# A change to a kernel

A Trainium2 kernel in raw Bass for eight cores. Each change is traced through the code before it is run; then its result is given, and at the end why.

## The inputs

From the reference program:

~~~python
kernel_name = 'mk_seq_postln_d1_jaxref_1024_d17573'
def setup_inputs(seed: int = 0):
    np.random.seed(seed)
    _w = jnp.asarray
    def _L0_attn_setup():
        import math
        import jax, jax.numpy as jnp
        import numpy as np
        DIM = 1024
        HID = 2048
        QKD = 128
        GSZ = 256
        NUM_BUCKETS = 32
        MAX_DIST = 128
        def _rel_pos_bias(rel_emb):
            pos = jnp.arange(GSZ)
            n = -(pos[None, :] - pos[:, None])
            nb = NUM_BUCKETS // 2
            ret = (n < 0).astype(jnp.int32) * nb
            n = jnp.abs(n)
            max_exact = nb // 2
            is_small = n < max_exact
            val_large = max_exact + (jnp.log(jnp.maximum(n, 1).astype(jnp.float32) / max_exact) / math.log(MAX_DIST / max_exact) * (nb - max_exact)).astype(jnp.int32)
            val_large = jnp.minimum(val_large, nb - 1)
            bucket = ret + jnp.where(is_small, n, val_large)
            return rel_emb[bucket, 0] * QKD ** 0.5
        key = jax.random.key(seed)
        ks = jax.random.split(key, 10)
        return {'x': jax.random.normal(ks[0], (4, 4096, DIM), dtype=jnp.float32), 'norm_g': jnp.ones((DIM,), jnp.float32), 'norm_b': jnp.zeros((DIM,), jnp.float32), 'W_h': 0.02 * jax.random.normal(ks[1], (DIM, HID * 2), jnp.float32), 'b_h': jnp.zeros((HID * 2,), jnp.float32), 'W_qk': 0.02 * jax.random.normal(ks[2], (DIM, QKD), jnp.float32), 'b_qk': jnp.zeros((QKD,), jnp.float32), 'qk_gamma': 1.0 + 0.02 * jax.random.normal(ks[3], (4, QKD), jnp.float32), 'qk_beta': jnp.zeros((4, QKD), jnp.float32), 'rel_emb': 0.02 * jax.random.normal(ks[4], (NUM_BUCKETS, 1), jnp.float32), 'W_o': 0.02 * jax.random.normal(ks[5], (HID, DIM), jnp.float32), 'b_o': jnp.zeros((DIM,), jnp.float32)}
    _L0_attn_in = _L0_attn_setup()
    def _L0_ffn_setup():
        import jax, jax.numpy as jnp
        import numpy as np
        HIDDEN = 1024
        INTER = 4096
        key = jax.random.key(seed)
        k1, k2, k3, k4, k5 = jax.random.split(key, 5)
        hidden_states = jax.random.normal(k1, (4, 2048, HIDDEN), dtype=jnp.float32)
        W1 = jax.random.normal(k2, (HIDDEN, INTER), dtype=jnp.float32) * (1.0 / np.sqrt(HIDDEN))
        b1 = jax.random.normal(k3, (INTER,), dtype=jnp.float32) * 0.02
        W2 = jax.random.normal(k4, (INTER, HIDDEN), dtype=jnp.float32) * (1.0 / np.sqrt(INTER))
        b2 = jax.random.normal(k5, (HIDDEN,), dtype=jnp.float32) * 0.02
        return {'hidden_states': hidden_states, 'W1': W1, 'b1': b1, 'W2': W2, 'b2': b2}
    _L0_ffn_in = _L0_ffn_setup()
    _d = {
        "L0_attn_x": _L0_attn_in["x"],
        "L0_attn_norm_g": _L0_attn_in["norm_g"],
        "L0_attn_norm_b": _L0_attn_in["norm_b"],
        "L0_attn_W_h": _L0_attn_in["W_h"],
        "L0_attn_b_h": _L0_attn_in["b_h"],
        "L0_attn_W_qk": _L0_attn_in["W_qk"],
        "L0_attn_b_qk": _L0_attn_in["b_qk"],
        "L0_attn_qk_gamma": _L0_attn_in["qk_gamma"],
        "L0_attn_qk_beta": _L0_attn_in["qk_beta"],
        "L0_attn_rel_emb": _L0_attn_in["rel_emb"],
        "L0_attn_W_o": _L0_attn_in["W_o"],
        "L0_attn_b_o": _L0_attn_in["b_o"],
        "L0_ffn_W1": _L0_ffn_in["W1"],
        "L0_ffn_b1": _L0_ffn_in["b1"],
        "L0_ffn_W2": _L0_ffn_in["W2"],
        "L0_ffn_b2": _L0_ffn_in["b2"],
    }
    _x0 = _d["L0_attn_x"]
    _d["L0_attn_x"] = jax.random.normal(jax.random.fold_in(jax.random.key(seed), 1), (8, 4096, 1024), dtype=_x0.dtype)
    del _x0
    return _d
~~~

## The kernel

This version passes the check below. Parts that the changes do not touch are left out, as marked.

~~~python
import numpy as np
import ml_dtypes
import concourse.bass as bass
import concourse.mybir as mybir
from concourse.bass_utils import run_bass_kernel_spmd
F32 = mybir.dt.float32
BF16 = mybir.dt.bfloat16
AF = mybir.ActivationFunctionType
ALU = mybir.AluOpType
DM = 1024
HID = 2048
QKD = 128
GSZ = 256
NTOK = 4096
NBUCK = 32
MAXD = 128
EPS = 1e-5
NT = 32
NB = 8
NU = 128
LAG = 8
ORDER = (6, 7, 0, 1, 2, 3, 4, 5)
def tok_tile(t):
    return 4 * ORDER[t // 4] + t % 4
P_NG, P_NB, P_BQK, P_QG, P_QB, P_BG, P_B1, P_N = 0, 8, 16, 17, 21, 25, 41, 73
def unit(u):
    if u < 32:
        return u % 8, u // 8
    return u // 4, u % 4
def v_bank(u):
    return (4, 5, 0, 1, 2, 3)[u % 6] if u < 12 else 4 + u % 2
def bias_slot(u):
    return (2, 3, 4, 5, 6, 6, 7, 7)[u] if u < 8 else u
def linkv_at(u):
    if u < 16:
        return ()
    if u < 24:
        return (2 * u - 32, 2 * u - 31)
    return (u - LAG,)
def t_slot(t):
    if t < 8:
        return (0, 0, 1, 2, 3, 4, 5, 6)[t]
    if t < 12:
        return (16, 19, 22, 25)[t - 8]
    return 16 * (t // 4) - 22 + 4 * (t % 4)
def stat_slot(t):
    return (12, 15, 18)[t - 8] if t < 11 else t_slot(t - 1)
def aff_slot(b):
    return 16 * b - 4
def qk_slot(b):
    return (10, 14)[b] if b < 2 else 16 * b
def lkt_slot(b):
    return (13, 17)[b] if b < 2 else 16 * b + 4
def pieces_before(t):
    return min(24, max(0, (t - 8) * 24 // 23))
def tiles_at(u):
    return [t for t in range(8) if t_slot(t) == u]
def block_at(slot_of, u):
    for b in range(NB):
        if slot_of(b) == u:
            return b
    return None
def build_program():
    nc = bass.Bass("TRN2", target_bir_lowering=False, dynamic_dma_scratch_size=4096)
    def din(name, shape, dtype=F32):
        return nc.dram_tensor(name, shape, dtype, kind="ExternalInput").ap()
    def dtmp(name, shape, dtype):
        return nc.dram_tensor(name, shape, dtype, kind="Internal").ap()
    x_h = din("x", [NTOK, DM])
    prm_h = din("prm", [128, P_N + 64])
    bv_h = din("bv", [128, HID])
    bo_h = din("bo", [128, DM])
    b2_h = din("b2", [128, DM])
    wv0_h = din("wv0", [4, 128, 1024])
    wv_h = din("wv", [3, 128, 4096])
    wg_h = din("wg", [4, 128, 4096])
    wqk_h = din("wqk", [128, 1024])
    wo_h = din("wo", [2, 128, 8192])
    w1_h = din("w1", [8, 128, 4096])
    w2_h = din("w2", [2, 128, 16384])
    rel_h = din("relt", [128, 512])
    out_h = nc.dram_tensor("out", [NTOK, DM], F32, kind="ExternalOutput").ap()
    v_sp = dtmp("v_sp", [NT, 128, HID], BF16)
    hd_sp = dtmp("hd_sp", [NB, 128, 1536], BF16)
    x2_sp = dtmp("x2_sp", [NTOK, DM], F32)
    x2b_sp = dtmp("x2b_sp", [NTOK, DM], BF16)
    w2_sp = dtmp("w2_sp", [2, 128, 16384], BF16)
    base = (nc.sbuf_base + 63) // 64 * 64
    def at(name, off, cols, dtype):
        return nc.alloc_sbuf_tensor_at(name, [128, cols], dtype, offset=base + off)
    nfm = at("nfm", 0, 8 * 4096, BF16)
    w1 = at("w1s", 0, 8 * 4096, BF16)
    wg = at("wgs", 65536, 4 * 4096, BF16)
    w2a = at("w2a", 65536, 16384, BF16)
    wo = at("wos", 98304, 2 * 8192, BF16)
    h1 = at("h1", 98304, 32 * 512, BF16)
    o = 131072
    biasT = at("biasT", o + 256, 512, F32)
    prm = at("prms", o + 3072, P_N + 64, F32)
    ident = prm[:, P_N:P_N + 64].bitcast(BF16)
    gs = at("gs", o + 2624, 4, F32)
    bs = at("bs", o + 2656, 4, F32)
# ... lines 103 to 140 left out
    for i in range(8):
        if i == 6:
            pb.append(nc.alloc_psum_tensor("pb6", [128, 1024], BF16))
        else:
            pb.append(nc.alloc_psum_tensor(f"pb{i}", [128, 512], F32))
    pT = pb[6]
    pT7 = pb[7][:, 0:256].bitcast(BF16)
    def sem(name):
        return nc.alloc_semaphore(name)
    def sems(name, n):
        return [nc.alloc_semaphore(f"{name}{i}") for i in range(n)]
# ... lines 152 to 156 left out
    d_bv = sems("d_bv", 4)
    d_wg = sems("d_wg", 4)
    d_wo = sems("d_wo", 2)
    d_T = sems("d_T", 2)
# ... lines 161 to 173 left out
    d_out = sems("d_out", 4)
    names = ("s_init s_initp s_zero s_wca s_wcd s_wcq s_bn s_mv s_ve s_rs s_nm s_n0 s_T s_nfa s_nfd s_aff s_vmm s_vad s_vsi s_lkv s_qk s_qks "
             "s_lk s_hd s_lkT s_lkt "
             "s_lba s_lbd s_g s_gsi s_q s_gat s_sim s_sma s_att s_wo s_xb s_pre s_x2bf s_x2f s_x2b "
             "s_w1 s_h1 s_w2 s_pr3 s_no3").split()
    S = {n: sem(n) for n in names}
    def ring(t, n):
        return t % n, t // n
    def v_buffer(w):
        if w < 16:
            return vse[:, w * 512:(w + 1) * 512]
        i = ((w // 4 - 4) % 3) * 4 + w % 4
        return vst[:, i * 512:(i + 1) * 512]
    def v_stored(q):
        i, n = ring(q - 4, 3)
        return d_vst[i], 16 * (n + 1)
    def wt(eng, s, v):
        if v > 0:
            eng.wait_ge(S[s] if isinstance(s, str) else s, v)
    def bn_half(ve, src, k, h):
        c = (k % 4) * 12 + 6 * h
        wt(ve, "s_mv", k - 3)
        ve.bn_stats(bnst[:, c:c + 6], src[:, 512 * h:512 * h + 512]).then_inc(S["s_bn"], 1)
    def bn_whole(ve, k):
        c = (k % 4) * 12
        wt(ve, "s_bn", 2 * k + 2)
        if k < 2 * NT + 8:
            wt(ve, "s_nm", k - 7)
        else:
            wt(ve, "s_no3", 2 * (k - 2 * NT - 7))
        m = (k % 8) * 2
        ve.bn_aggr(mv[:, m:m + 2], bnst[:, c:c + 12]).then_inc(S["s_mv"], 1)
    def bn_stats(ve, src, k):
        bn_half(ve, src, k, 0)
        bn_half(ve, src, k, 1)
        bn_whole(ve, k)
    def add_eps(gp, k):
        j = k % 8
        wt(gp, "s_mv", k + 1)
        gp.tensor_scalar(veps[:, j:j + 1], mv[:, 2 * j + 1:2 * j + 2], EPS, None, ALU.add).then_inc(S["s_ve"], 1)
    def power(gp, k):
        j = k % 8
        wt(gp, "s_ve", k + 1)
        gp.tensor_tensor(rstd[:, j:j + 1], veps[:, j:j + 1], mhalf[:, 0:1], ALU.pow).then_inc(S["s_rs"], 1)
    def rs_chain(gp, k):
        add_eps(gp, k)
        power(gp, k)
    def shift(gp, k):
        j = k % 8
        wt(gp, "s_rs", k + 1)
        gp.tensor_scalar(nmr[:, j:j + 1], mv[:, 2 * j:2 * j + 1], rstd[:, j:j + 1], -1.0,
                         ALU.mult, ALU.mult).then_inc(S["s_nm"], 1)
    def nfm_tok(t, c):
        b, i = divmod(t, 4)
        o_ = b * 4096 + c * 512 + i * 128
        return nfm[:, o_:o_ + 128]
    def x_tile(t):
        if t < 8:
            return xs[:, t * 1024:(t + 1) * 1024]
        i = (t - 8) % 3
        return xt[:, i * 1024:(i + 1) * 1024]
    def x_landed(eng, t):
        if t < 8:
            eng.wait_ge(d_xs[t], 16)
        else:
            i, n = ring(t - 8, 3)
            eng.wait_ge(d_x[i], 16 * (n + 1))
    def n0_tile(t):
        if t < 8:
            return n0s[:, t * 1024:(t + 1) * 1024]
        return n0[:, (t % 2) * 1024:(t % 2 + 1) * 1024]
    def emit_sync(sy):
        def load_x_first(t):
            sy.dma_start(out=x_tile(t), in_=x_h[t * 128:(t + 1) * 128, :]).then_inc(d_xs[t], 16)
        def load_bv(s):
            sy.dma_start(out=bv[:, s * 512:(s + 1) * 512],
                         in_=bv_h[:, s * 512:(s + 1) * 512]).then_inc(d_bv[s], 16)
        def load_wv_first(c):
            sy.dma_start(out=wvf[:, c * 1024:(c + 1) * 1024],
                         in_=wv0_h[c, :, :]).then_inc(d_wvf[c], 16)
        load_x_first(0)
        load_x_first(1)
        sy.dma_start(out=prm[:], in_=prm_h[:, :]).then_inc(d_prm, 16)
        load_wv_first(0)
        load_wv_first(1)
        load_x_first(2)
        load_wv_first(2)
        load_wv_first(3)
        load_x_first(3)
        load_x_first(4)
        load_bv(0)
        for t in range(5, 8):
            load_x_first(t)
        load_bv(1)
        sy.dma_start(out=wqkf[:], in_=wqk_h[:, :]).then_inc(d_wqk, 16)
        load_bv(2)
        load_bv(3)
        def load_x(t):
            i, n = ring(t - 8, 3)
            if t >= 11:
                wt(sy, "s_n0", t - 2)
            sy.dma_start(out=xt[:, i * 1024:(i + 1) * 1024], in_=x_h[t * 128:(t + 1) * 128, :]).then_inc(d_x[i], 16)
        def columns(t):
            wt(sy, "s_n0", t + 1)
            if t == 8:
                wt(sy, "s_T", 8)
            b, i = divmod(t, 4)
            dst = nfm[:, b * 4096:(b + 1) * 4096].rearrange("p (c t) -> p c t", c=8)[:, :, i * 128:(i + 1) * 128]
            sy.dma_start_transpose(out=dst, in_=n0_tile(t)).then_inc(d_T[t % 2], 16)
        def store_v(q):
            wt(sy, "s_vsi", 4 * q + 4)
            if q < 4:
                src, landed = vse[:, q * 2048:(q + 1) * 2048], d_vse
            else:
                i = (q - 4) % 3
                src, landed = vst[:, i * 2048:(i + 1) * 2048], d_vst[i]
            if q < 8:
                s, t0 = q // 2, (q % 2) * 4
                dst = bass.AP(v_sp.tensor, t0 * 128 * HID + s * 512, [[HID, 128], [128 * HID, 4], [1, 512]])
            else:
                dst = v_sp[q, :, :]
            sy.dma_start(out=dst, in_=src).then_inc(landed, 16)
        def store_h(b):
            i, n = ring(b, 2)
            wt(sy, "s_hd", b + 1)
            sy.dma_start(out=hd_sp[b, :, :], in_=hst[:, i * 1536:(i + 1) * 1536]).then_inc(d_hst[i], 16)
# ... lines 300 to 303 left out
        for u in range(0, NU + 6):
            for t in range(8, NT):
                if t_slot(t) == u:
                    columns(t)
                    if t + 3 < NT:
# ... lines 309 to 323 left out
        def load_xr(t):
            i, n = ring(t, 4)
            if n:
                wt(sy, d_x2o[i], 16 * n)
            sy.dma_start(out=xr[:, i * 1024:(i + 1) * 1024], in_=x_h[tok_tile(t) * 128:(tok_tile(t) + 1) * 128, :]).then_inc(d_xr[i], 16)
        def load_heads(b):
            i, n = ring(b, 2)
            wt(sy, d_hst[i], 16 * (ORDER[b] // 2 + 1))
            sy.dma_start(out=hring[:, i * 1536:(i + 1) * 1536], in_=hd_sp[ORDER[b], :, :]).then_inc(d_hr[i], 16)
        wt(sy, "s_vmm", NU)
        wt(sy, "s_vad", NU)
        wt(sy, "s_lkv", NU)
# ... lines 336 to 342 left out
        def store_x2(t):
            i, n = ring(t, 4)
            wt(sy, "s_x2b", t + 1)
            sy.dma_start(out=x2_sp[t * 128:(t + 1) * 128, :], in_=xr[:, i * 1024:(i + 1) * 1024]).then_inc(d_x2o[i], 16)
        def store_x2bf(t):
            i, n = ring(t, 4)
            wt(sy, "s_x2bf", t + 1)
            sy.dma_start(out=x2b_sp[t * 128:(t + 1) * 128, :],
                         in_=x2bf[:, i * 1024:(i + 1) * 1024]).then_inc(d_xbo[i], 16)
        def load_xfm(b):
            i, n = ring(b, 2)
            for k in range(4):
                wt(sy, d_xbo[k], 16 * (b + 1))
            sy.dma_start_transpose(out=xfm[:, i * 4096:(i + 1) * 4096].rearrange("p (c t) -> p c t", c=8),
                                   in_=x2b_sp[b * 512:(b + 1) * 512, :]).then_inc(d_xfm[i], 16)
        def load_w2(part, h, j):
            dst, lo, n = ((w2a, 0, 16), (w2b, 16, 8), (w2c, 24, 8))[part]
            c = lo * 512 + j * 2048
            wt(sy, d_w2p[4 * h + c // 4096], 16 * 4)
            sy.dma_start(out=dst[:, h * n * 512 + j * 2048:h * n * 512 + (j + 1) * 2048],
                         in_=w2_sp[h, :, c:c + 2048]).then_inc(d_w2[2 * part + h], 16)
        for b in range(NB):
# ... lines 365 to 368 left out
            if b + 1 < NB:
# ... lines 370 to 372 left out
                if b + 2 < NB:
                    load_heads(b + 2)
            else:
                wt(sy, "s_gat", 16 * NB)
                load_xfm(0)
# ... lines 378 to 383 left out
                    load_w2(0, 0, t % 4)
        rest = [(0, 0, 3), (2, 0, 0), (2, 0, 1), (1, 0, 0), (1, 0, 1)]
        rest += [(0, 1, 0), (0, 1, 1), (0, 1, 2), (0, 1, 3), (2, 1, 0), (2, 1, 1), (1, 1, 0), (1, 1, 1)]
        for n, (part, h, j) in enumerate(rest):
            wt(sy, "s_w1", 2 * n)
            if (part, h, j) == (1, 0, 0):
                wt(sy, "s_wo", 8 * NB)
            load_w2(part, h, j)
        for b in range(NB):
            for t in range(4 * b, 4 * b + 4):
                i = t % 4
                if b == 0:
                    wt(sy, d_x2o[i], 16 * 8)
                else:
                    wt(sy, d_out[i], 16 * b)
                sy.dma_start(out=xr[:, i * 1024:(i + 1) * 1024], in_=x2_sp[t * 128:(t + 1) * 128, :]).then_inc(d_x2r[i], 16)
            if b + 2 < NB:
                wt(sy, "s_w1", 32 * b + 32)
                load_xfm(b + 2)
            for t in range(4 * b, 4 * b + 4):
                i = t % 4
                r = tok_tile(t) * 128
                if t == NT - 1:
                    for h in range(2):
                        wt(sy, "s_no3", 2 * t + h + 1)
                        sy.dma_start(out=out_h[r:r + 128, h * 512:(h + 1) * 512],
                                     in_=xr[:, i * 1024 + h * 512:i * 1024 + (h + 1) * 512]).then_inc(d_out[i], 16)
                else:
                    wt(sy, "s_no3", 2 * t + 2)
                    sy.dma_start(out=out_h[r:r + 128, :], in_=xr[:, i * 1024:(i + 1) * 1024]).then_inc(d_out[i], 16)
        for i in range(4):
            wt(sy, d_out[i], 16 * (8 + i // 3))
    def emit_gpsimd(gp):
        gp.memset(mhalf[:], -0.5).then_inc(S["s_initp"], 1)
        def load_wv(s):
            for c in (0, 2048):
                gp.dma_start(out=wv[:, s * 4096 + c:s * 4096 + c + 2048],
                             in_=wv_h[s - 1, :, c:c + 2048]).then_inc(d_wv[s], 16)
        wt(gp, "s_initp", 1)
        def norm0(t):
            j = t % 8
            if t not in (1, 4, 5, 6, 7):
                rs_chain(gp, t)
            x_landed(gp, t)
            shift(gp, t)
            if t in (0, 3, 4, 5, 6):
                add_eps(gp, t + 1)
            wt(gp, "s_nm", t + 1)
            if t >= 10:
                wt(gp, d_T[t % 2], 16 * ((t - 8) // 2))
            gp.tensor_scalar(n0_tile(t), x_tile(t), rstd[:, j:j + 1], nmr[:, j:j + 1],
                             ALU.mult, ALU.add).then_inc(S["s_n0"], 1)
            if t in (0, 3, 4, 5, 6):
                power(gp, t + 1)
        def head_lk(b):
            wt(gp, "s_qks", b + 1)
            wt(gp, "s_init", 1)
            wt(gp, "s_lkT", b)
            gp.tensor_scalar(lkfm[:], qkf[:], gs[:, 3:4], bs[:, 3:4], ALU.mult, ALU.add).then_inc(S["s_lk"], 1)
        def heads(b):
            i, n = ring(b, 2)
            if n:
                wt(gp, d_hst[i], 16 * n)
            for k, h in ((0, 0), (1, 2)):
                gp.tensor_scalar(hst[:, i * 1536 + k * 512:i * 1536 + (k + 1) * 512], qkf[:],
                                 gs[:, h:h + 1], bs[:, h:h + 1], ALU.mult, ALU.add)
            gp.tensor_scalar(hst[:, i * 1536 + 1024:i * 1536 + 1536], qkf[:],
                             gs[:, 1:2], bs[:, 1:2], ALU.mult, ALU.add).then_inc(S["s_hd"], 1)
        def load_wo(j, p):
            c = p * 1024
            gp.dma_start(out=wo[:, j * 8192 + c:j * 8192 + c + 1024],
                         in_=wo_h[j, :, c:c + 1024]).then_inc(d_wo[j], 16)
        for t in range(NT):
            norm0(t)
            if t in (3, 6, 7):
                load_wv((1, 0, 0, 2, 3)[t - 3])
            if t == 7:
                head_lk(0)
                heads(0)
            if t == 8:
                head_lk(1)
                heads(1)
            if t % 4 == 1 and t >= 13:
                head_lk(t // 4 - 1)
                heads(t // 4 - 1)
            for k in range(pieces_before(t), pieces_before(t + 1)):
                if k == 16:
                    wt(gp, "s_wca", 4)
                    wt(gp, "s_wcd", 4)
                if k < 16:
                    j, c = k // 4, (k % 4) * 1024
                    gp.dma_start(out=wg[:, j * 4096 + c:j * 4096 + c + 1024],
                                 in_=wg_h[j, :, c:c + 1024]).then_inc(d_wg[j], 16)
                else:
                    load_wo(0, k - 16)
        head_lk(7)
        heads(7)
        def load_w1(k, j):
            o_ = ORDER[k] * 4096 + j * 1024
            gp.dma_start(out=w1[:, o_:o_ + 1024], in_=w1_h[k, :, j * 1024:(j + 1) * 1024]).then_inc(d_w1[k], 16)
        def cast_w2(p):
            h, c = p // 16, (p % 16) * 1024
            gp.dma_start(out=w2_sp[h, :, c:c + 1024], in_=w2_h[h, :, c:c + 1024]).then_inc(d_w2p[p // 4], 16)
        for b in range(NB):
            for e in range(16):
                if b and e in (0, 4, 8, 12):
                    wt(gp, "s_g", 16 * b + e)
                    load_w1(b - 1, e // 4)
                if b == 0 and e < 8:
                    if e == 0:
                        wt(gp, "s_lkv", 16)
                        wt(gp, d_vse, 16 * 4)
                    wt(gp, "s_g", e)
                    load_wo(1, e)
                if e in ((10, 14), (2, 5, 7, 10, 14), ())[min(b, 1) + b // (NB - 1)]:
                    wt(gp, "s_g", 16 * b + e)
                    cast_w2((e - 10) // 4 if b == 0 else 5 * b - 3 + (2, 5, 7, 10, 14).index(e))
            for t in range(4 * b, 4 * b + 4):
                if b == NB - 1:
                    wt(gp, "s_g", 16 * NB)
                    load_w1(7, t % 4)
                rs_chain(gp, NT + t)
                i = t % 4
                if t >= 8:
                    wt(gp, "s_x2f", t - 7)
                shift(gp, NT + t)
                if t == 0:
                    gp.wait_ge(d_b2, 16)
                wt(gp, "s_x2f", t + 1)
                gp.tensor_tensor(xr[:, i * 1024:(i + 1) * 1024], xr[:, i * 1024:(i + 1) * 1024], b2[:],
                                 ALU.add).then_inc(S["s_x2b"], 1)
        for t in range(NT):
            rs_chain(gp, 2 * NT + t)
    def emit_tensor(te):
        def warm(n):
            wt(te, "s_zero", 1)
            for _ in range(n):
                te.matmul(pb[3][:], vst[:, 0:128], vst[:, 128:640], start=True, stop=True)
        def transposes(t):
            wt(te, "s_n0", t + 1)
            if t == 0:
                te.wait_ge(d_prm, 16)
            wt(te, "s_nfa", t)
            wt(te, "s_nfd", t)
            src = n0_tile(t)
            for c in range(8):
                dst = pT[:, c * 128:(c + 1) * 128] if c < 4 else pT7[:, (c - 4) * 128:(c - 3) * 128]
                mm = te.transpose(dst, src[:, c * 128:(c + 1) * 128], ident)
            mm.then_inc(S["s_T"], 1)
        def qk(b):
            wt(te, "s_wcq", 1)
            wt(te, "s_nfa", 8)
            wt(te, "s_nfd", 8)
            wt(te, "s_aff", b - 1)
            for c in range(8):
                o_ = b * 4096 + c * 512
                mm = te.matmul(pb[7][:], wqk[:, c * 128:(c + 1) * 128], nfm[:, o_:o_ + 512],
                               start=(c == 0), stop=(c == 7))
            mm.then_inc(S["s_qk"], 1)
        def lk_transpose(b):
            wt(te, "s_lk", b + 1)
            for i in range(4):
                mm = te.transpose(pT[:, i * 128:(i + 1) * 128], lkfm[:, i * 128:(i + 1) * 128], ident)
            mm.then_inc(S["s_lkT"], 1)
        def v_unit(u):
            t, s = unit(u)
            if t == 0:
                if s:
                    te.wait_ge(d_wv[s], 16 * 2)
            if s == 0:
                wt(te, "s_nfa", min(t + 1, 8))
                wt(te, "s_nfd", min(t + 1, 8))
                wt(te, "s_aff", t // 4 - 1)
            wt(te, "s_vad", max([p + 1 for p in range(u) if v_bank(p) == v_bank(u)], default=0))
            for c in range(8):
                if u == 0:
                    wt(te, "s_wca", min(c + 1, 4))
                    wt(te, "s_wcd", c - 3)
                mm = te.matmul(pb[v_bank(u)][:], nfm_tok(t, c), wv[:, s * 4096 + c * 512:s * 4096 + (c + 1) * 512],
                               start=(c == 0), stop=(c == 7))
            mm.then_inc(S["s_vmm"], 1)
        def linkv_unit(w):
            t, s = unit(w)
            wt(te, "s_vsi", w + 1)
            wt(te, "s_lkt", t // 4 + 1)
            l_ = (t // 4 % 2) * 512 + (t % 4) * 128
            te.matmul(pb[s][:], lktm[:, l_:l_ + 128], v_buffer(w),
                      start=(t == 0), stop=(t == NT - 1)).then_inc(S["s_lkv"], 1)
        def sim(k):
            b, g = divmod(k, 2)
            if b < 2:
                wt(te, "s_hd", ORDER[b] + 1)
            else:
                wt(te, d_hr[b % 2], 16 * (b // 2))
            if k == 0:
# ... lines 579 to 581 left out
            for j in range(2):
                kk = o_ + 512 + g * 256 + j * 128
                mm = te.matmul(pb[7][:, j * 256:(j + 1) * 256], hring[:, kk:kk + 128],
                               hring[:, o_ + g * 256:o_ + (g + 1) * 256],
                               start=(j == 0), stop=(j == 1), skip_group_check=True)
            mm.then_inc(S["s_sim"], 1)
        warm(18)
        for u in range(NU):
            for t in tiles_at(u):
                for b in range(NB):
                    if lkt_slot(b) < u and (t == 0 or lkt_slot(b) >= t_slot(t - 1)):
                        wt(te, "s_lkt", b + 1)
                    if qk_slot(b) < u and (t == 0 or qk_slot(b) >= t_slot(t - 1)):
                        wt(te, "s_qks", b + 1)
                transposes(t)
                if t < 2:
                    warm((8, 6)[t])
            if (b := block_at(qk_slot, u)) is not None:
                qk(b)
            if (b := block_at(lkt_slot, u)) is not None:
                wt(te, "s_nfa", 8)
                wt(te, "s_nfd", 8)
# ... lines 604 to 611 left out
        def gate_mm(b, e):
            n = 16 * b + e
            if b == 0 and e % 4 == 0:
                te.wait_ge(d_wg[e // 4], 16 * 4)
            wt(te, "s_gsi", n - 1)
            if n < 2:
                wt(te, "s_vad", NU - 1 + n)
            for c in range(8):
                w_ = (e // 4) * 4096 + c * 512 + (e % 4) * 128
                o_ = ORDER[b] * 4096 + c * 512
                mm = te.matmul(pb[4 + n % 2][:], wg[:, w_:w_ + 128], nfm[:, o_:o_ + 512],
                               start=(c == 0), stop=(c == 7))
            mm.then_inc(S["s_g"], 1)
        def quad_mm(b, e):
            n = 16 * b + e
# ... lines 627 to 638 left out
            for g in range(2):
                for j in range(2):
                    a_ = ((b + 1) % 2) * 1024 + g * 512 + j * 256
                    v_ = (2 * g + j) * 2048 + e * 128
                    mm = te.matmul(ps[:, g * 256:(g + 1) * 256], vb[:, v_:v_ + 128], attnT[:, a_:a_ + 256],
                                   start=False, stop=(j == 1), skip_group_check=True)
            mm.then_inc(S["s_q"], 1)
        def wo_mm(t, h):
            b, i = divmod(t, 4)
            if t == 0:
                te.wait_ge(d_wo[h], 16 * 8)
            wt(te, "s_pre", 2 * t + h - 1)
            for k in range(16):
                if i == 0 and h == 0:
                    wt(te, "s_gat", 16 * b + k + 1)
                mm = te.matmul(pb[2 + h][:], gated[:, k * 512 + i * 128:k * 512 + (i + 1) * 128],
                               wo[:, h * 8192 + k * 512:h * 8192 + (k + 1) * 512], start=(k == 0), stop=(k == 15))
            mm.then_inc(S["s_wo"], 1)
        for b in range(NB):
            lag = 2 if b == 0 else 1
            for e in range(16):
                gate_mm(b, e)
# ... lines 661 to 672 left out
        for b in range(NB):
            wt(te, d_xfm[b % 2], 16 * (b // 2 + 1))
            for ci in range(32):
# ... lines 676 to 678 left out
                if n < 2:
                    wt(te, "s_gsi", 16 * NB)
                wt(te, "s_h1", n - 1)
                for c in range(8):
                    w_ = ORDER[ci // 4] * 4096 + c * 512 + (ci % 4) * 128
                    x_ = (b % 2) * 4096 + c * 512
                    mm = te.matmul(pb[4 + n % 2][:], w1[:, w_:w_ + 128], xfm[:, x_:x_ + 512],
                                   start=(c == 0), stop=(c == 7))
                mm.then_inc(S["s_w1"], 1)
            for i in range(4):
                t = 4 * b + i
                for h in range(2):
                    if t == 0:
                        wt(te, "s_gat", 16 * NB)
                        wt(te, "s_pre", 2 * NT)
                    wt(te, "s_pr3", 2 * (t - 2) + h + 1)
                    ps = pb[(i % 2) * 2 + h]
                    for ci in range(32):
                        if t == 0 and ci in (0, 16, 24):
                            part = (0, 16, 24).index(ci)
                            te.wait_ge(d_w2[2 * part + h], 16 * (4, 2, 2)[part])
                        if i == 0 and h == 0:
                            wt(te, "s_h1", 32 * b + ci + 1)
                        if ci < 16:
                            w_ = w2a[:, h * 8192 + ci * 512:h * 8192 + (ci + 1) * 512]
                        elif ci < 24:
                            w_ = w2b[:, h * 4096 + (ci - 16) * 512:h * 4096 + (ci - 15) * 512]
                        else:
                            w_ = w2c[:, h * 4096 + (ci - 24) * 512:h * 4096 + (ci - 23) * 512]
                        mm = te.matmul(ps[:], h1[:, ci * 512 + i * 128:ci * 512 + (i + 1) * 128], w_,
                                       start=(ci == 0), stop=(ci == 31))
                    mm.then_inc(S["s_w2"], 1)
    def emit_scalar(sc):
        sc.wait_ge(S["s_initp"], 1)
        sc.activation(mhalf[:, 1:2], mhalf[:, 0:1], AF.Silu)
        def cast_wv(c):
            sc.wait_ge(d_wvf[c // 2], 16)
            sc.copy(wv[:, c * 512:(c + 1) * 512], wvf[:, c * 512:(c + 1) * 512]).then_inc(S["s_wca"], 1)
        sc.wait_ge(d_prm, 16)
        def nfm_evict(t):
            wt(sc, "s_T", t + 1)
            for c in range(4):
                a = sc.activation(nfm_tok(t, c), pT[:, c * 128:(c + 1) * 128], AF.Identity,
                                  bias=prm[:, P_NB + c:P_NB + c + 1], scale=prm[:, P_NG + c:P_NG + c + 1])
            a.then_inc(S["s_nfa"], 1)
        def v_silu(w):
            if w % 4 == 0 and w >= 28:
                sc.wait_ge(*v_stored(w // 4 - 3))
                wt(sc, "s_lkv", w - 8)
            wt(sc, "s_vad", w + 1)
            sc.activation(v_buffer(w), vtmp[:, (w % 3) * 512:(w % 3 + 1) * 512], AF.Silu).then_inc(S["s_vsi"], 1)
        for u in range(NU):
            for t in tiles_at(u):
                nfm_evict(t)
                if t < 2:
                    cast_wv(2 * t)
                    cast_wv(2 * t + 1)
            if u == 8:
                sc.wait_ge(d_wqk, 16)
                sc.copy(wqk[:], wqkf[:]).then_inc(S["s_wcq"], 1)
            if (b := block_at(qk_slot, u)) is not None:
                wt(sc, "s_qk", b + 1)
                wt(sc, "s_hd", b)
                sc.activation(qkf[:], pb[7][:], AF.Silu, bias=prm[:, P_BQK:P_BQK + 1]).then_inc(S["s_qks"], 1)
            for w in range(u + 1):
                if bias_slot(w) == u:
                    v_silu(w)
        def gate_silu(b, e):
            n = 16 * b + e
            wt(sc, "s_g", n + 1)
            wt(sc, "s_gat", n - 2)
            if n == 0:
                wt(sc, "s_vsi", NU)
            sc.activation(gate[:, (n % 3) * 512:(n % 3 + 1) * 512], pb[4 + n % 2][:], AF.Silu,
                          bias=prm[:, P_BG + e:P_BG + e + 1]).then_inc(S["s_gsi"], 1)
        def x2_f32(t):
            i, k = t % 4, (NT + t) % 8
            wt(sc, "s_nm", NT + t + 1)
            wt(sc, "s_x2bf", t + 1)
            sc.activation(xr[:, i * 1024:(i + 1) * 1024], xr[:, i * 1024:(i + 1) * 1024], AF.Identity,
                          bias=nmr[:, k:k + 1], scale=rstd[:, k:k + 1]).then_inc(S["s_x2f"], 1)
        for b in range(NB):
            for e in range(16):
                gate_silu(b, e)
                if b == 0 and e == 0:
                    wt(sc, "s_lkv", NU)
                    sc.wait_ge(*v_stored(30))
                    for s in range(2):
                        sc.copy(linkv[:, s * 512:(s + 1) * 512], pb[s][:]).then_inc(S["s_lba"], 1)
                if b and e == 2:
                    x2_f32(4 * b - 1)
            for i in range(4):
                if i:
                    x2_f32(4 * b + i - 1)
        for b in range(NB):
            for ci in range(32):
                n = 32 * b + ci
                if b == 0 and ci == 4:
                    x2_f32(NT - 1)
                wt(sc, "s_w1", n + 1)
                sc.activation(h1[:, ci * 512:(ci + 1) * 512], pb[4 + n % 2][:], AF.Relu,
                              bias=prm[:, P_B1 + ci:P_B1 + ci + 1]).then_inc(S["s_h1"], 1)
    def emit_vector(ve):
        def scale_heads():
            ve.wait_ge(d_prm, 16)
            for h, scl in ((0, 1.0 / GSZ), (1, 1.0 / NTOK), (2, 1.0), (3, 1.0)):
                ve.tensor_scalar(gs[:, h:h + 1], prm[:, P_QG + h:P_QG + h + 1], scl, None, ALU.mult)
                i_ = ve.tensor_scalar(bs[:, h:h + 1], prm[:, P_QB + h:P_QB + h + 1], scl, None, ALU.mult)
            i_.then_inc(S["s_init"], 1)
        def stats_a(t):
            x_landed(ve, t)
            bn_stats(ve, x_tile(t), t)
        def nfm_evict(t):
            wt(ve, "s_T", t + 1)
            for c in range(4, 8):
                a = ve.tensor_scalar(nfm_tok(t, c), pT7[:, (c - 4) * 128:(c - 3) * 128],
                                     prm[:, P_NG + c:P_NG + c + 1], prm[:, P_NB + c:P_NB + c + 1],
                                     ALU.mult, ALU.add)
            a.then_inc(S["s_nfd"], 1)
        def affine(b, half):
            for i in range(2):
                wt(ve, d_T[i], 16 * (2 * b - 2))
            for c in range(4 * half, 4 * half + 4):
                o_ = b * 4096 + c * 512
                a = ve.tensor_scalar(nfm[:, o_:o_ + 512], nfm[:, o_:o_ + 512],
                                     prm[:, P_NG + c:P_NG + c + 1], prm[:, P_NB + c:P_NB + c + 1],
                                     ALU.mult, ALU.add)
            if half:
                a.then_inc(S["s_aff"], 1)
        def attn(k):
            b, g = divmod(k, 2)
            wt(ve, "s_sim", k + 1)
            wt(ve, "s_att", k)
            if k == 0:
                wt(ve, "s_hd", 8)
                wt(ve, "s_init", 2)
            ve.tensor_tensor(sims[:], pb[7][:], biasT[:], ALU.add).then_inc(S["s_sma"], 1)
            wt(ve, "s_sma", k + 1)
            if b >= 2:
                wt(ve, "s_q", 16 * (b - 1))
            a_ = ((b + 1) % 2) * 1024 + g * 512
            ve.scalar_tensor_tensor(attnT[:, a_:a_ + 512], sims[:], 0.0, sims[:], ALU.max, ALU.mult).then_inc(S["s_att"], 1)
        def cast_wv(c):
            ve.wait_ge(d_wvf[c // 2], 16)
            ve.tensor_copy(wv[:, c * 512:(c + 1) * 512], wvf[:, c * 512:(c + 1) * 512]).then_inc(S["s_wcd"], 1)
        def v_bias(w):
            t, s = unit(w)
            if t == 0:
                ve.wait_ge(d_bv[s], 16)
            wt(ve, "s_vmm", w + 1)
            wt(ve, "s_vsi", w - 2)
            ve.tensor_tensor(vtmp[:, (w % 3) * 512:(w % 3 + 1) * 512], pb[v_bank(w)][:],
                             bv[:, s * 512:(s + 1) * 512], ALU.add).then_inc(S["s_vad"], 1)
        ve.memset(vst[:, 0:640], 0.0).then_inc(S["s_zero"], 1)
        stats_a(0)
        stats_a(1)
        scale_heads()
        for u in range(NU):
            for t in tiles_at(u):
                nfm_evict(t)
                if t == 0:
                    stats_a(2)
                if t == 1:
                    for c in range(4, 8):
                        cast_wv(c)
            if u < 5:
                stats_a(u + 3)
            for t in range(8, NT):
                if stat_slot(t) == u:
                    stats_a(t)
            for b in range(2, NB):
                if u in (aff_slot(b), aff_slot(b) + 1):
                    affine(b, u - aff_slot(b))
            if u == 40:
                ve.wait_ge(d_rel, 16)
                ve.tensor_scalar(biasT[:], biasT[:], float(QKD) ** 0.5, None, ALU.mult).then_inc(S["s_init"], 1)
            if (b := block_at(lkt_slot, u)) is not None:
                wt(ve, "s_lkT", b + 1)
                if b >= 2:
                    wt(ve, "s_lkv", max(w for w in range(NU) if unit(w)[0] // 4 == b - 2) + 1)
                ve.tensor_copy(lktm[:, (b % 2) * 512:(b % 2 + 1) * 512], pT[:, 0:512]).then_inc(S["s_lkt"], 1)
            if u in (123, 126):
                attn((u - 123) // 3)
            for w in range(u + 1):
                if bias_slot(w) == u:
                    v_bias(w)
        def product(b, e):
            n = 16 * b + e
            wt(ve, "s_q", n + 1)
            wt(ve, "s_gsi", n + 1)
            ve.tensor_tensor(gated[:, e * 512:(e + 1) * 512], pb[n % 2][:],
                             gate[:, (n % 3) * 512:(n % 3 + 1) * 512], ALU.mult).then_inc(S["s_gat"], 1)
        def x_plus(t):
            i, n = ring(t, 4)
            if t == 0:
                ve.wait_ge(d_bo, 16)
            ve.wait_ge(d_xr[i], 16 * (n + 1))
            ve.scalar_tensor_tensor(xr[:, i * 1024:(i + 1) * 1024], xr[:, i * 1024:(i + 1) * 1024], 2.0, bo[:],
                                    ALU.mult, ALU.add).then_inc(S["s_xb"], 1)
        def pre2(t, h):
            i = t % 4
            o_ = i * 1024 + h * 512
            wt(ve, "s_wo", 2 * t + h + 1)
            wt(ve, "s_xb", t + 1)
            ve.tensor_tensor(xr[:, o_:o_ + 512], pb[2 + h][:], xr[:, o_:o_ + 512], ALU.add).then_inc(S["s_pre"], 1)
        def x2_bf16(t):
            i, k = t % 4, (NT + t) % 8
            wt(ve, "s_rs", NT + t + 1)
            if t >= 4:
                wt(ve, d_xbo[i], 16 * (t // 4))
            if t == 0:
                ve.wait_ge(*v_stored(31))
                ve.wait_ge(*v_stored(29))
            ve.tensor_scalar(x2bf[:, i * 1024:(i + 1) * 1024], xr[:, i * 1024:(i + 1) * 1024],
                             mv[:, 2 * k:2 * k + 1], rstd[:, k:k + 1], ALU.subtract, ALU.mult).then_inc(S["s_x2bf"], 1)
# ... lines 894 to 936 left out
        def _(e):
            emit_sync(e)
        @block.gpsimd
        def _(e):
            emit_gpsimd(e)
        @block.tensor
        def _(e):
            emit_tensor(e)
        @block.scalar
        def _(e):
            emit_scalar(e)
        @block.vector
        def _(e):
            emit_vector(e)
    return nc
def _bucket(n):
    nb = NBUCK // 2
    exact = nb // 2
    ret = nb if n < 0 else 0
    a = abs(n)
    if a < exact:
        return ret + a
    num = np.log(np.float32(a) / np.float32(exact), dtype=np.float32)
    den = np.float32(np.log(MAXD / exact))
    return ret + min(exact + int(np.float32(num / den) * np.float32(nb - exact)), nb - 1)
def _rel_index():
    table = np.array([_bucket(n) for n in range(-255, 256)])
    p = np.arange(128)[:, None, None]
    c = np.arange(2)[None, :, None]
    i = np.arange(256)[None, None, :]
    return table[i - (128 * c + p) + 255].reshape(128, 512)
_PROG = []
def _chunked(w, cols):
    k, n = w.shape
    r = w.reshape(k // 128, 128, n // cols, cols).transpose(2, 1, 0, 3)
    return np.ascontiguousarray(r.reshape(n // cols, 128, (k // 128) * cols))
def kernel(**inputs):
    if not _PROG:
        _PROG.append(build_program())
    nc = _PROG[0]
# ... lines 977 to 988 left out
    base = {
        "prm": np.ascontiguousarray(prm),
        "bv": np.tile(bh[:HID], (128, 1)),
        "bo": np.tile(a["L0_attn_b_o"], (128, 1)),
        "b2": np.tile(a["L0_ffn_b2"], (128, 1)),
        "wv0": _chunked(wh[:, :512], 512).reshape(128, 4, 1024).transpose(1, 0, 2).copy(),
        "wv": _chunked(wh[:, 512:HID], 512),
        "wg": _chunked(wh[:, HID:], 512),
        "wqk": _chunked(a["L0_attn_W_qk"], 128)[0],
        "wo": _chunked(a["L0_attn_W_o"], 512),
# ... lines 999 to 1007 left out
~~~

## The check

Each version is built for the chip and then run in the instruction-level simulator with its race detector on. The run must end, and the outputs must be finite and agree with the reference within bounds. A version can fail by a data race, a semaphore race, a deadlock, NaN or inf, wrong values, a read of memory that it has not written, or a refusal by the build. The simulator fills memory that was never written with NaN and refuses most reads of bytes that still belong to an earlier tile. The race detector takes semaphore waits and drains, with what follows from them, as order. Queue order serves between TensorE's matmuls and transposes, except in the row-tile case below; on another engine it does not order a compute instruction's write after an earlier compute instruction's read, whatever the distance. It also counts as data races, when nothing orders them, two engines on one PSUM bank and 32-partition quadrant, reads included; two matmuls from different row tiles of one tiling mode into one bank and quadrant; and two Pool instructions in which different Q7 cores both read or both write the same 16 partitions, the cores being counted from each operand's start partition. A wait on an engine's compute instruction covers its earlier compute instructions. Most reads of SBUF or PSUM bytes last written under another tensor's name are refused, padding included.

## Change 1, to the kernel above

~~~diff
--- before.py
+++ after.py
@@ -30,7 +30,7 @@
 def v_bank(u):
     return (4, 5, 0, 1, 2, 3)[u % 6] if u < 12 else 4 + u % 2
 def bias_slot(u):
-    return (2, 3, 4, 5, 6, 6, 7, 7)[u] if u < 8 else u
+    return (5, 5, 6, 6, 6, 7, 7, 7)[u] if u < 8 else u
 def linkv_at(u):
     if u < 16:
         return ()
@@ -44,7 +44,7 @@
         return (16, 19, 22, 25)[t - 8]
     return 16 * (t // 4) - 22 + 4 * (t % 4)
 def stat_slot(t):
-    return (12, 15, 18)[t - 8] if t < 11 else t_slot(t - 1)
+    return (9, 12, 18)[t - 8] if t < 11 else t_slot(t - 1)
 def aff_slot(b):
     return 16 * b - 4
 def qk_slot(b):
@@ -52,7 +52,7 @@
 def lkt_slot(b):
     return (13, 17)[b] if b < 2 else 16 * b + 4
 def pieces_before(t):
-    return min(24, max(0, (t - 8) * 24 // 23))
+    return min(16, max(0, (t - 8) * 16 // 23))
 def tiles_at(u):
     return [t for t in range(8) if t_slot(t) == u]
 def block_at(slot_of, u):
@@ -227,6 +227,8 @@
         b, i = divmod(t, 4)
         o_ = b * 4096 + c * 512 + i * 128
         return nfm[:, o_:o_ + 128]
+    def columns_at(c):
+        return pT[:, c * 128:(c + 1) * 128] if c < 5 else pT7[:, (c - 5) * 128:(c - 4) * 128]
     def x_tile(t):
         if t < 8:
             return xs[:, t * 1024:(t + 1) * 1024]
@@ -422,18 +424,18 @@
         wt(gp, "s_initp", 1)
         def norm0(t):
             j = t % 8
-            if t not in (1, 4, 5, 6, 7):
+            if t not in (1, 5, 6, 7):
                 rs_chain(gp, t)
             x_landed(gp, t)
             shift(gp, t)
-            if t in (0, 3, 4, 5, 6):
+            if t in (0, 4, 5, 6):
                 add_eps(gp, t + 1)
             wt(gp, "s_nm", t + 1)
             if t >= 10:
                 wt(gp, d_T[t % 2], 16 * ((t - 8) // 2))
             gp.tensor_scalar(n0_tile(t), x_tile(t), rstd[:, j:j + 1], nmr[:, j:j + 1],
                              ALU.mult, ALU.add).then_inc(S["s_n0"], 1)
-            if t in (0, 3, 4, 5, 6):
+            if t in (0, 4, 5, 6):
                 power(gp, t + 1)
         def head_lk(b):
             wt(gp, "s_qks", b + 1)
@@ -455,29 +457,26 @@
                          in_=wo_h[j, :, c:c + 1024]).then_inc(d_wo[j], 16)
         for t in range(NT):
             norm0(t)
-            if t in (3, 6, 7):
-                load_wv((1, 0, 0, 2, 3)[t - 3])
-            if t == 7:
-                head_lk(0)
-                heads(0)
-            if t == 8:
-                head_lk(1)
-                heads(1)
+            if t in (4, 6, 7):
+                load_wv((1, 0, 2, 3)[t - 4])
+            if t in (8, 9):
+                head_lk(t - 8)
+                heads(t - 8)
             if t % 4 == 1 and t >= 13:
                 head_lk(t // 4 - 1)
                 heads(t // 4 - 1)
             for k in range(pieces_before(t), pieces_before(t + 1)):
-                if k == 16:
-                    wt(gp, "s_wca", 4)
-                    wt(gp, "s_wcd", 4)
-                if k < 16:
-                    j, c = k // 4, (k % 4) * 1024
-                    gp.dma_start(out=wg[:, j * 4096 + c:j * 4096 + c + 1024],
-                                 in_=wg_h[j, :, c:c + 1024]).then_inc(d_wg[j], 16)
-                else:
-                    load_wo(0, k - 16)
-        head_lk(7)
-        heads(7)
+                j, c = k // 4, (k % 4) * 1024
+                gp.dma_start(out=wg[:, j * 4096 + c:j * 4096 + c + 1024],
+                             in_=wg_h[j, :, c:c + 1024]).then_inc(d_wg[j], 16)
+        wt(gp, "s_wca", 4)
+        wt(gp, "s_wcd", 4)
+        for p in range(8):
+            if p == 4:
+                head_lk(7)
+                heads(7)
+            wt(gp, "s_vmm", 108 + 2 * p)
+            load_wo(0, p)
         def load_w1(k, j):
             o_ = ORDER[k] * 4096 + j * 1024
             gp.dma_start(out=w1[:, o_:o_ + 1024], in_=w1_h[k, :, j * 1024:(j + 1) * 1024]).then_inc(d_w1[k], 16)
@@ -527,8 +526,7 @@
             wt(te, "s_nfd", t)
             src = n0_tile(t)
             for c in range(8):
-                dst = pT[:, c * 128:(c + 1) * 128] if c < 4 else pT7[:, (c - 4) * 128:(c - 3) * 128]
-                mm = te.transpose(dst, src[:, c * 128:(c + 1) * 128], ident)
+                mm = te.transpose(columns_at(c), src[:, c * 128:(c + 1) * 128], ident)
             mm.then_inc(S["s_T"], 1)
         def qk(b):
             wt(te, "s_wcq", 1)
@@ -717,8 +715,8 @@
         sc.wait_ge(d_prm, 16)
         def nfm_evict(t):
             wt(sc, "s_T", t + 1)
-            for c in range(4):
-                a = sc.activation(nfm_tok(t, c), pT[:, c * 128:(c + 1) * 128], AF.Identity,
+            for c in range(5):
+                a = sc.activation(nfm_tok(t, c), columns_at(c), AF.Identity,
                                   bias=prm[:, P_NB + c:P_NB + c + 1], scale=prm[:, P_NG + c:P_NG + c + 1])
             a.then_inc(S["s_nfa"], 1)
         def v_silu(w):
@@ -790,8 +788,8 @@
             bn_stats(ve, x_tile(t), t)
         def nfm_evict(t):
             wt(ve, "s_T", t + 1)
-            for c in range(4, 8):
-                a = ve.tensor_scalar(nfm_tok(t, c), pT7[:, (c - 4) * 128:(c - 3) * 128],
+            for c in range(5, 8):
+                a = ve.tensor_scalar(nfm_tok(t, c), columns_at(c),
                                      prm[:, P_NG + c:P_NG + c + 1], prm[:, P_NB + c:P_NB + c + 1],
                                      ALU.mult, ALU.add)
             a.then_inc(S["s_nfd"], 1)
@@ -841,8 +839,10 @@
                 if t == 1:
                     for c in range(4, 8):
                         cast_wv(c)
-            if u < 5:
-                stats_a(u + 3)
+            if u < 4:
+                stats_a(u + 3 + (u > 1))
+            if u == 1:
+                stats_a(5)
             for t in range(8, NT):
                 if stat_slot(t) == u:
                     stats_a(t)
~~~

### Trace

1. The hunks in order.
- `bias_slot`: units 0..7 move to slots (5,5,6,6,6,7,7,7); shifts `v_bias` (DVE) and `v_silu` (ACT); s_vad, s_vsi, vtmp, banks of `v_bank`.
- `stat_slot`: tiles 8, 9 move to u=9, 12; s_mv, s_nm, d_x.
- `pieces_before`: 16 wg pieces only; d_wg.
- `columns_at`: c<5 in pT (bank 6), c=5..7 in pT7 (bank 7).
- `norm0`: tile 4's add_eps/power move out of norm0(3) into norm0(4); s_ve, s_rs.
- Pool loop: load_wv(1) after t=4; heads 0, 1 after t=8, 9; load_wo(0,·) after the loop under s_wca, s_wcd, s_vmm; head 7 at p=4.
- `transposes`, both `nfm_evict`: use `columns_at`, split 5/3.
- DVE: stats order 3 (u0), 4 and 5 (u1), 6 (u2), 7 (u3).

2. Shapes and banks. pT is [128,1024] bf16; c=4 writes columns 512:640, inside bank 6. pT7 is 256 fp32 = 512 bf16; c=5..7 use 0:384. ACT reads bank 6 only, DVE bank 7 only, both after `wt(.., "s_T", t + 1)`. The next transposes wait `s_nfa` t and `s_nfd` t. `lk_transpose` overwrites pT[0:512] only after `s_nfa` 8 and `s_nfd` 8. All eight nfm chunks are still written, and `v_unit` waits on both semaphores. No shared bank arises.

3. Pool stats chain. add_eps order: 0,1,2,3,4,5,6,7,8. Powers: 0, 1 (end of norm0(0)), 2, 3, 4 (rs_chain), 5, 6, 7 (ends of norm0(4..6)), 8. Each k appears once in order, so `s_ve` k+1 and `s_rs` k+1 still name tile k. DVE stats: u0→3; u1→`1+3+0`=4, then 5; u2→`2+3+1`=6; u3→7. In order, so `s_bn` 2k+2 and `s_mv` k+1 hold.

4. Early schedule, deadlock question. t_slot for t<8 is (0,0,1,2,3,4,5,6). unit(u)=(u%8, u//8), so u=0..7 have s=0. Banks for u=0..7: 4,5,0,1,2,3,4,5. `v_unit(6)` waits s_vad 1, `v_unit(7)` s_vad 2. The call of `v_unit` lies in lines 604 to 611, which are left out; the transposes of slot u come before it in the printed part.
- DVE u5: evict(6) needs s_T 7, PE slot 5, which depends on no s_vad. Then v_bias(0), v_bias(1) need s_vmm 1, 2: met.
- PE u6: transposes(7), then v_unit(6) waits s_vad 1, given at DVE u5.
- DVE u6: evict(7), v_bias(2), v_bias(3) waits s_vsi 1, v_bias(4) waits s_vsi 2. ACT u5 ran v_silu(0), (1) after evict(6), needing s_vad 1, 2.
- DVE u7: v_bias(5,6,7) wait s_vsi 3,4,5 (ACT u6: v_silu(2,3,4) need s_vad 3,4,5) and s_vmm 8; v_unit(7) needs s_vad 2.
- v_unit(8..11) need s_vad 3,4,5,6; v_unit(12), bank 4, needs 7.
No cycle. w stays in increasing order, so the vtmp ring guard `wt(ve, "s_vsi", w - 2)` is intact.

5. load_wv. `(1, 0, 2, 3)[t - 4]` gives 1, 2, 3 for t=4, 6, 7. v_unit(8) waits `d_wv[1]` 32, issued after norm0(4), which needs s_mv up to 6 (stats 5, DVE u1). Loading later than before only adds order to the destination.

6. Pool with heads moved. Order: norm0(8), head_lk(0), heads(0), norm0(9), head_lk(1), heads(1), norm0(10).
- norm0(8) needs s_mv 9: stats_a(8) at DVE u9, needing d_x[0] and `s_nm` 1. Are the first x loads reachable? Lines 300 to 303 are left out. DVE u9 needs v_bias(8), s_vmm 9: PE u8, independent of Pool beyond norm0(7).
- head_lk(0) needs s_qks 1: PE qk(0) at u10, ACT u10. PE reaches u10 through v_unit(9), s_vad 4.
- norm0(9) needs stats_a(9), DVE u12: v_bias(11) needs s_vsi 9 and s_vmm 12. PE u11 is free; lk_transpose(0) at PE u13 waits s_lk 1, already issued.
- head_lk(1) needs s_qks 2: ACT u14 waits s_qk 2 and `s_hd` 1 (heads(0), done). PE u14 follows u13; DVE u13 copies lktm after s_lkT 1. `wt(gp, "s_lkT", b)` = 1 met.
- PE u17 lk_transpose(1) waits s_lk 2: given. norm0(10) needs stats at DVE u18 and d_T[0] 16 from columns(8), which waits s_n0 9.
With the old stat slots (12, 15), norm0(8) and (9) would come late: stats 9 at u15 needs only PE u14, so no cycle in either form. With 9, 12 the chain resolves.

7. Races from the heads move. qkf: rewritten by ACT under `s_hd` b; read under `s_qks` b+1. lkfm: rewritten under `s_lkT` b. Bank 7: qk(1) at u14 overwrites the bank ACT reads for b=0 at u10. Is it ordered? PE u13 waits s_lk 1, which follows `s_qks` 1 on Pool, so qk(1) comes after the read. hst ring guard `d_hst` is unchanged. s_hd order stays 0,1,2 (t=13),…,6 (t=29),7.

8. n0 and xt. norm0(8) writes n0[0:1024], and now has fewer predecessors: before, it followed head_lk(0) (s_qks 1) and stats at DVE u12; now only stats at DVE u9. norm0(9) now follows stats at u12 instead of u15. If n0 or xt shared bytes with an early buffer, that order would count. Their offsets are in lines 103 to 140, left out. What norm0(8) still inherits: DVE's evict(7) (s_T 8), s_vsi 6 through v_bias(8), s_vmm 9, hence s_wca 4 and the DVE casts. It no longer inherits the `wqkf` read (s_wcq). The printed lines show no such overlap.

9. wg pieces. `(t-8)*16//23`: t=10→1, t=20→8, t=31→16, pieces_before(32)=16. k=0..15 all issue, four per j, matching `d_wg` 64. Piece 0 issues after norm0(9) and heads(1), later than the former issue after t=8 with heads(1); it still follows s_qks 2.

10. wo half 0. The removed waits s_wca 4, s_wcd 4 reappear before the loop. Eight pieces, `d_wo[0]` = 128 as `wo_mm` expects. Deadlock question: p=0..3 wait s_vmm 108..114. qk_slot(7)=112, lkt_slot(7)=116. PE reaches s_vmm 114 (unit 113) needing: lk_transpose(6) at u100 (head_lk(6) at t=29), qk(7) with s_aff 6, from affine(7) at DVE u108/109 waiting d_T 192 (columns 30, 31, after norm0(31), before these waits). ACT u112 waits s_hd 7, given by heads(6). Then p=4: head_lk(7) needs s_qks 8, s_lkT 7; PE u116 gets s_lk 8. p=4..7 wait 116..122; sim(0) needs s_hd ORDER[0]+1=7, attn(0) at u123 needs s_hd 8, both given. The wo DMAs issue later than before with the same guards plus more.

11. The later Pool loop begins with `s_lkv` 16 and `d_vse`, unchanged, after s_vmm 122.

12. Weighing. No cycle, miscount, bank clash or illegal operand was found in the printed lines. The riskiest new accesses are the earlier norm0(8) write to n0, whose layout is unprinted and which is bounded by `wt(gp, "s_mv", k + 1)` behind DVE u9, and the fifth transpose in bank 6, closed by `wt(te, "s_nfa", t)`. A race through an unseen alias remains possible. The version is expected to pass.

Verdict before the run: it passes the check (chance of passing: 82 in 100).

### Result

The version passed the check. It also gave the right result on a Trainium2 chip.

## Why change 1 passed

A near version failed with a data race:

~~~text
PsumBankConflict: PSUM bank conflict (core 0): Activation READ(pb7) and the earlier DVE READ(pb7) both use PSUM bank 7, partitions 0-31, and nothing orders them: the earlier instruction is DVE instruction #18 and engine Activation is only synchronized with DVE instructions through #7.
[cut]
~~~

From that version to this one:

~~~diff
--- before.py
+++ after.py
@@ -229,5 +229,5 @@
         return nfm[:, o_:o_ + 128]
     def columns_at(c):
-        return pT[:, c * 128:(c + 1) * 128] if c < 4 else pT7[:, (c - 4) * 128:(c - 3) * 128]
+        return pT[:, c * 128:(c + 1) * 128] if c < 5 else pT7[:, (c - 5) * 128:(c - 4) * 128]
     def x_tile(t):
         if t < 8:
~~~

The most exposed place is the new 5/3 split of the evictions. Both `nfm_evict` functions wait only on `wt(.., "s_T", t + 1)`, and nothing orders ACT against DVE there. The rule, from the check's description and the Trainium skill, "PSUM — Partial Sum Buffer": two engines may not use one bank and 32-partition quadrant unordered, reads included. In the passing kernel the split by bank protected these reads: ACT took pT only, DVE pT7 only.

`columns_at` with `c < 5` keeps that split. ACT's `for c in range(5)` reads pT up to column 640 of 1024, all bank 6. DVE's `range(5, 8)` reads pT7 columns 0:384, bank 7.

The near version had `c < 4`. Chunk 4 then lay at pT7[0:128] and was read by ACT, while DVE read chunks 5 to 7 at pT7[128:512]. The columns are disjoint but the bank is shared, which fits the message: "Activation READ(pb7) and the earlier DVE READ(pb7) both use PSUM bank 7, partitions 0-31". The pair is likely ACT's fifth activation and one of DVE's `tensor_scalar` evictions, instruction #18. Message and skill page agree; the page reports wrong data and a collision error for such reads on the chip, though no chip run of the near version is shown.

The trace in hindsight. Step 2 decided it: "ACT reads bank 6 only, DVE bank 7 only", with 512:640 and 0:384 correct. One statement in step 8 is worth checking: "It no longer inherits the `wqkf` read (s_wcq)". norm0(8) follows DVE u9, which follows `v_bias(8)`; that waits `s_vsi` 6, given by `v_silu(5)` at ACT u7. The `wqk` copy comes at ACT u8, so that link is absent from the printed waits and the statement stands. No step of the trace is found false. Step 8's doubt about an unprinted overlap of n0 or xt is settled by the race-detector pass. Steps 4, 6 and 10 rested on the left-out call of `v_unit`; step 6 also on the left-out first x loads, step 10 on the left-out part of `sim`.

To carry over. When a change moves work between ScalarE and VectorE in a PSUM eviction that shares one wait, check that the index-to-bank mapping moves with the loop bounds, so that each engine still reads its own bank; disjoint columns of one bank and quadrant do not suffice.
